# A change to a kernel

A Trainium2 kernel in Tile for eight cores. Each change is traced through the code before it is run; then its result is given, and at the end why.

## The inputs

From the reference program:

~~~python
kernel_name = 'mk_adaln_d1_jaxref_r4_c55e5d'
_drawn_inputs = setup_float32
def setup_float32(seed: int=0):
    np.random.seed(seed)
    _w = jnp.asarray
    def _L0_attn_setup():
        import jax, jax.numpy as jnp
        import numpy as np
        B, T = (4, 512)
        D_MODEL = 256
        N_HEADS = 8
        HEAD_DIM = 64
        KV_LRANK = 64
        def _orthogonalize_per_head(w):
            chunks = w.reshape(N_HEADS, HEAD_DIM, D_MODEL)
            def ns(m):
                A = m @ m.T
                Bm = 1.5 * jnp.eye(HEAD_DIM, dtype=m.dtype) - 0.5 * A
                return Bm @ m
            return jax.vmap(ns)(chunks).reshape(w.shape)
        key = jax.random.key(0)
        ks = jax.random.split(key, 6)
        def lin(k, out_dim, in_dim):
            bound = 1.0 / np.sqrt(in_dim)
            return jax.random.uniform(k, (out_dim, in_dim), jnp.float32, -bound, bound)
        Wq = _orthogonalize_per_head(lin(ks[0], N_HEADS * HEAD_DIM, D_MODEL))
        return {'x': jax.random.normal(ks[1], (B, T, D_MODEL), jnp.float32), 'Wq': Wq, 'Wkv_down': lin(ks[2], KV_LRANK, D_MODEL), 'Wk_up': lin(ks[3], N_HEADS * HEAD_DIM, KV_LRANK), 'Wv_up': lin(ks[4], N_HEADS * HEAD_DIM, KV_LRANK), 'Wo': lin(ks[5], D_MODEL, N_HEADS * HEAD_DIM)}
    _L0_attn_in = _L0_attn_setup()
    def _L0_ffn_setup():
        import jax, jax.numpy as jnp
        import numpy as np
        R = 64
        key = jax.random.key(0)
        k1, k2, k3 = jax.random.split(key, 3)
        B, S, D_IN, D_OUT = (8, 1024, 256, 256)
        x = jax.random.normal(k1, (B, S, D_IN), dtype=jnp.float32)
        weight = jax.random.normal(k2, (D_OUT, D_IN), dtype=jnp.float32) * (1.0 / np.sqrt(D_IN))
        disha = jax.random.normal(k3, (R, D_OUT), dtype=jnp.float32) * 0.01
        return {'x': x, 'weight': weight, 'disha': disha}
    _L0_ffn_in = _L0_ffn_setup()
    _L0_c = _w((lambda *s: np.random.randn(*s).astype(np.float32) * 0.05)(16, 256))
    _L0_wmod = _w((lambda *s: np.random.randn(*s).astype(np.float32) * 0.05)(256, 6 * 256) * 256 ** (-0.5))
    _d = {'L0_attn_x': _L0_attn_in['x'], 'L0_attn_Wq': _L0_attn_in['Wq'], 'L0_attn_Wkv_down': _L0_attn_in['Wkv_down'], 'L0_attn_Wk_up': _L0_attn_in['Wk_up'], 'L0_attn_Wv_up': _L0_attn_in['Wv_up'], 'L0_attn_Wo': _L0_attn_in['Wo'], 'L0_ffn_weight': _L0_ffn_in['weight'], 'L0_ffn_disha': _L0_ffn_in['disha'], 'L0_c': _L0_c, 'L0_wmod': _L0_wmod}
    _x0 = _d['L0_attn_x']
    _d['L0_attn_x'] = jax.random.normal(jax.random.fold_in(jax.random.key(0), 1), (16, 1024, 256), dtype=_x0.dtype)
    del _x0
    return _d
def setup_float32(seed=0):
    import zlib
    import numpy as np
    out = dict(_drawn_inputs(seed))
    spreads = {}
    factors = {'L0_attn_Wq': 8.0,
     'L0_attn_Wkv_down': 8.0,
     'L0_attn_Wk_up': 8.0,
     'L0_attn_Wv_up': 8.0,
     'L0_attn_Wo': 8.0,
     'L0_ffn_weight': 5.997,
     'L0_ffn_disha': 37.496}
    for name, (base, spread) in spreads.items():
        noise = np.random.default_rng([zlib.crc32(name.encode()), seed]).standard_normal(out[name].shape)
        drawn = base * np.exp(spread * noise) if base else spread * noise
        out[name] = jnp.asarray(drawn.astype(out[name].dtype))
    for name, factor in factors.items():
        out[name] = (out[name] * factor).astype(out[name].dtype)
    return out
def setup_inputs():
    return {k: jnp.asarray(v).astype(jnp.bfloat16) for k, v in setup_float32(0).items()}
~~~

## The kernel

This version passes the check below.

~~~python
import concourse.tile as tile
from concourse import bass, mybir
from concourse.libnrt import (
    PhysicalAddress,
    get_dma_mask_from_physical,
    logical_to_physical_core_id,
)
from concourse.masks import make_identity
F32 = mybir.dt.float32
F16 = mybir.dt.float16
BF = mybir.dt.bfloat16
ACT = mybir.ActivationFunctionType
ALU = mybir.AluOpType
AX = mybir.AxisListType
ENG = mybir.EngineType
N_B = 2
EPS = 1e-5
def input_shard_spec():
    eight = ("core_a", "core_b", "hbm")
    return {
        "L0_attn_x": (eight, None, None),
        "L0_c": (eight, None),
    }
def kernel(tc, ins, outs):
    nc = tc.nc
    x = ins["L0_attn_x"]
    out = outs[0]
    with (
        tc.sbuf_pool(name="const", bufs=1) as const,
        tc.sbuf_pool(name="work", bufs=2) as work,
        tc.psum_pool(name="mx", bufs=2) as mxp,
        tc.psum_pool(name="sp", bufs=1) as sp,
        tc.psum_pool(name="acc", bufs=2) as accp,
    ):
        _body(tc, nc, ins, x, out, const, work, mxp, sp, accp)
def _body(tc, nc, ins, x, out, const, work, mxp, sp, accp):
    V, S, G, T = nc.vector, nc.scalar, nc.gpsimd, nc.tensor
    sbank = [sp.tile([128, 512], F32, name=f"sbank{h}") for h in range(2)]
    def ring():
        return mxp.tile([128, 2, 512], F32, tag="mx", name="mx")
    def acc(shape, dt=F32):
        return accp.tile(shape, dt, tag="acc", name="acc")
    warm = const.tile([128, 512], F16, name="warm")
    V.memset(warm[:], 0.0)
    def keep_warm(n, cols=512):
        t = ring()
        for _ in range(n):
            T.matmul(
                t[:, 0, 0:cols], lhsT=warm[:, 0:128], rhs=warm[:, 0:cols],
                start=True, stop=True,
            )
    xs = [const.tile([128, 4, 256], BF, name=f"x_{f}") for f in range(4)]
    def load_x(f, half=None):
        b, qh = divmod(f, 2)
        ts = slice(0, 4) if half is None else slice(half * 2, half * 2 + 2)
        nc.sync.dma_start(
            xs[f][:, ts],
            x[b, qh * 512 : (qh + 1) * 512, :].rearrange("(p t) d -> p t d", t=4)[:, ts],
        )
    cT = const.tile([128, 2, N_B], BF, name="cT")
    with nc.allow_non_contiguous_dma(reason="512 values of c, transposed"):
        for b in range(N_B):
            nc.scalar.dma_start(
                cT[:, :, b], ins["L0_c"][b, :].rearrange("(k p) -> p k", p=128)
            )
    S.preload_act_table_set("natural_log_exp_and_others")
    load_x(0, 0)
    load_x(0, 1)
    load_x(1)
    wmod = const.tile([128, 2, 1536], BF, name="wmod")
    wmod_v = ins["L0_wmod"].rearrange("(k p) n -> p k n", p=128)
    nc.sync.dma_start(wmod[:, :, 0:512], wmod_v[:, :, 0:512])
    wd = const.tile([64, 256], BF, name="wd")
    nc.sync.dma_start(wd[:], ins["L0_attn_Wkv_down"][:, :])
    wq = const.tile([128, 4, 256], BF, name="wq")
    nc.sync.dma_start(wq[:], ins["L0_attn_Wq"].rearrange("(k p) n -> p k n", p=128))
    wk = const.tile([128, 4, 64], BF, name="wk")
    nc.sync.dma_start(wk[:], ins["L0_attn_Wk_up"].rearrange("(k p) n -> p k n", p=128))
    load_x(2)
    load_x(3)
    nc.sync.dma_start(wmod[:, :, 512:1536], wmod_v[:, :, 512:1536])
    wo = const.tile([128, 2, 512], BF, name="wo")
    nc.sync.dma_start(wo[:], ins["L0_attn_Wo"].rearrange("(k p) n -> p k n", p=128))
    wv = const.tile([128, 4, 64], BF, name="wv")
    nc.sync.dma_start(wv[:], ins["L0_attn_Wv_up"].rearrange("(k p) n -> p k n", p=128))
    wf = const.tile([128, 2, 256], BF, name="wf")
    nc.sync.dma_start(wf[:], ins["L0_ffn_weight"].rearrange("(k p) n -> p k n", p=128))
    dish = const.tile([128, 256], BF, name="dish")
    for i in range(2):
        nc.sync.dma_start(dish[i * 64 : (i + 1) * 64, :], ins["L0_ffn_disha"][:, :])
    idf = const.tile([128, 128], F32, name="idf")
    make_identity(nc, idf[:])
    id16 = const.tile([128, 128], F16, name="id16")
    G.tensor_copy(id16[:], idf[:])
    idb = const.tile([128, 128], BF, name="idb")
    G.tensor_copy(idb[:], idf[:])
    ones = const.tile([128, 128], F16, name="ones")
    G.memset(ones[:], 0.0)
    G.memset(ones[0:1, :], 16.0)
    G.memset(ones[64:65, :], 16.0)
    N_M = 2
    mrow = []
    m16 = []
    for i in range(N_M):
        t = const.tile([128, 512], F16, name=f"mrow{i}")
        G.memset(t[:], 0.0)
        mrow.append(t)
        t = const.tile([128, 32], F16, name=f"m16_{i}")
        G.memset(t[:], 0.0)
        m16.append(t)
    def stats(src, mv, k):
        st = work.tile([128, 6], F32, tag="bnst", name="bnst", bufs=4)
        V.bn_stats(st[:], src)
        V.bn_aggr(mv[:, k, :], st[:])
    def rstd_of(mv, rs, ks):
        ln = work.tile([128, 8], F32, tag="lnv", name="lnv")
        S.activation(ln[:, ks], mv[:, ks, 1], ACT.Ln, bias=eps_t[:, 0:1])
        S.activation(rs[:, ks], ln[:, ks], ACT.Exp, scale=-0.5)
    eps_t = const.tile([128, 1], F32, name="eps_t")
    V.memset(eps_t[:], EPS)
    xn = [None, None]
    lnst = {}
    def ln1_alloc(b):
        mv = work.tile([128, 8, 2], F32, tag="mv1", name="mv1")
        rs = work.tile([128, 8], F32, tag="rs1", name="rs1")
        nb = work.tile([128, 8], F32, tag="nb1", name="nb1")
        lnst[b] = mv, rs, nb
    def xn_alloc(b):
        xn[b] = work.tile([128, 8, 256], F16, tag="xn", name="xn", bufs=1)
    bn_ = {}
    def ln1_bn(b, k):
        bn_[(b, k)] = work.tile([128, 6], F32, tag="bnst", name="bnst", bufs=4)
        V.bn_stats(bn_[(b, k)][:], xs[b * 2 + k // 4][:, k % 4, :])
    def ln1_ag(b, k):
        V.bn_aggr(lnst[b][0][:, k, :], bn_[(b, k)][:])
    def ln1_rs(b, half):
        mv, rs, nb = lnst[b]
        rstd_of(mv, rs, slice(half * 4, half * 4 + 4))
    def ln1_nb(b, half):
        mv, rs, nb = lnst[b]
        ks = slice(half * 4, half * 4 + 4)
        V.scalar_tensor_tensor(
            nb[:, ks], mv[:, ks, 0], -1.0, rs[:, ks], ALU.mult, ALU.mult
        )
    def ln1_norm(b, half, on_act, which=(0, 1, 2, 3)):
        mv, rs, nb = lnst[b]
        for i in which:
            k = half * 4 + i
            src = xs[b * 2 + half][:, i, :]
            if i in on_act:
                S.activation(
                    xn[b][:, k, :], src, ACT.Identity,
                    scale=rs[:, k : k + 1], bias=nb[:, k : k + 1],
                )
            else:
                V.tensor_scalar(
                    xn[b][:, k, :], src, mv[:, k, 0:1], rs[:, k : k + 1],
                    ALU.subtract, ALU.mult,
                )
    sil = const.tile([128, 2, N_B], F32, name="sil")
    sil_b = const.tile([128, 3, 2, N_B], BF, name="sil_b")
    modT = const.tile([128, 4, 2, N_B], F32, name="modT")
    gate = const.tile([128, 2, N_B, 256], F32, name="gate")
    sl_ = {}
    def silu_1():
        e = work.tile([128, 2, N_B], F32, tag="ce", name="ce", bufs=1)
        sl_["e"] = e
        V.tensor_scalar_max(e[:], cT[:], -80.0)
        S.activation(e[:], e[:], ACT.Exp, scale=-1.0)
    def silu_2():
        V.tensor_scalar_add(sl_["e"][:], sl_["e"][:], 1.0)
    def silu_3():
        V.reciprocal(sl_["e"][:], sl_["e"][:])
    def silu_4():
        V.tensor_mul(sil[:], cT[:], sl_["e"][:])
    rem = work.tile([128, 2, N_B], F32, tag="crem", name="crem", bufs=1)
    def silu_5():
        V.tensor_copy(sil_b[:, 0], sil[:])
    def silu_6():
        V.tensor_sub(rem[:], sil[:], sil_b[:, 0])
    def silu_7():
        V.tensor_copy(sil_b[:, 1], rem[:])
    def silu_8():
        V.tensor_sub(rem[:], rem[:], sil_b[:, 1])
        V.tensor_copy(sil_b[:, 2], rem[:])
        G.tensor_copy(rep[:], sil_b[:].unsqueeze(4).to_broadcast([128, 3, 2, N_B, 128]))
    rep = work.tile([128, 3, 2, N_B, 128], BF, tag="x1b", name="silrep", bufs=1)
    def modulation_T(js):
        ps = acc([128, 2, 2, N_B])
        for i, j in enumerate(js):
            blk = (0, 1, 3, 4)[j]
            for c in range(2):
                n = 0
                for k in range(2):
                    for s in range(2):
                        T.matmul(
                            ps[:, i, c, :],
                            lhsT=wmod[:, k, blk * 256 + c * 128 : blk * 256 + (c + 1) * 128],
                            rhs=sil_b[:, s, k, :],
                            start=n == 0, stop=n == 3,
                        )
                        n += 1
        for i, j in enumerate(js):
            V.tensor_scalar_add(modT[:, j], ps[:, i], float(j % 2))
    scratch = []
    def gates(b, j):
        ps = acc([128, 256])
        blk = (2, 5)[j]
        n = 0
        for k in range(2):
            for s in range(3):
                T.matmul(
                    ps[:], lhsT=rep[:, s, k, b, :],
                    rhs=wmod[:, k, blk * 256 : (blk + 1) * 256],
                    start=n == 0, stop=n == 5,
                )
                n += 1
        if not scratch:
            scratch.append(work.tile([128, 4, 256], F32, tag="xn", name="scr", bufs=1))
        g = scratch[0][:, j, :]
        S.copy(g, ps[:])
        pos = work.tile([128, 256], F32, tag="oT", name="gpos")
        neg = work.tile([128, 256], F32, tag="oT", name="gneg")
        G.tensor_scalar_max(pos[:], g, 0.25)
        G.tensor_scalar_min(neg[:], g, -0.25)
        G.tensor_scalar(g, g, 0.0, None, ALU.is_ge)
        G.tensor_sub(pos[:], pos[:], neg[:])
        G.tensor_mul(pos[:], pos[:], g)
        G.tensor_add(gate[:, j, b, :], pos[:], neg[:])
    wdT = const.tile([128, 2, 128], F16, name="wdT")
    A = const.tile([128, 2, 4, 2, 64], F16, name="A")
    Bg = [const.tile([128, 4, 256], F16, name=f"Bg{b}") for b in range(N_B)]
    sbrow = [const.tile([128, 256], F32, name=f"sbrow{b}") for b in range(N_B)]
    avg = const.tile([128, 128], F16, name="avg")
    G.memset(avg[:], 1.0 / 256.0)
    W2g = [const.tile([128, 2, 256], F16, name=f"W2g{b}") for b in range(N_B)]
    def weights_q():
        ps = acc([128, 2, 64], BF)
        for k in range(2):
            T.transpose(ps[:, k, :], wd[:, k * 128 : (k + 1) * 128], idb[0:64, 0:64])
        for i in range(2):
            V.tensor_copy(wdT[:, :, i * 64 : (i + 1) * 64], ps[:])
    def weights_A():
        for h in range(2):
            pa = ring()
            for c in range(2):
                for p in range(4):
                    T.matmul(
                        pa[:, h, c * 256 + p * 64 : c * 256 + (p + 1) * 64],
                        lhsT=wq[h * 64 : (h + 1) * 64, p, c * 128 : (c + 1) * 128],
                        rhs=wk[h * 64 : (h + 1) * 64, p, :],
                        start=True, stop=True,
                    )
            src = pa[:, h, :].rearrange("d (c p r) -> d c p r", c=2, p=4)
            if h == 0:
                V.tensor_scalar_mul(A[:, :, :, h, :], src, 0.125)
            else:
                S.mul(A[:, :, :, h, :], src, 0.125)
    woT = const.tile([128, 4, 256], BF, name="woT")
    W2 = const.tile([128, 2, 256], F32, name="W2")
    Bw = {}
    def w_oT(half):
        ps = acc([128, 2, 256], BF)
        for j in range(2):
            for o in range(2):
                T.transpose(
                    ps[:, j, o * 128 : (o + 1) * 128],
                    wo[:, o, (half * 2 + j) * 128 : (half * 2 + j + 1) * 128],
                    idb[:],
                )
        S.copy(woT[:, half * 2 : half * 2 + 2, :], ps[:])
    def w_2():
        ps = acc([128, 2, 256], BF)
        for c in range(2):
            for o in range(2):
                T.transpose(
                    ps[:, c, o * 128 : (o + 1) * 128],
                    wf[:, o, c * 128 : (c + 1) * 128], idb[:],
                )
        S.copy(W2[:], ps[:])
        G.tensor_tensor(
            W2[:], W2[:], dish[:].unsqueeze(1).to_broadcast([128, 2, 256]), ALU.add
        )
    def w_B(half):
        if half == 0:
            Bw[0] = const.tile([128, 4, 256], F16, name="Bw")
        pb = acc([128, 2, 256])
        for j in range(2):
            p = half * 2 + j
            for h in range(2):
                hs = slice(h * 64, (h + 1) * 64)
                T.matmul(
                    pb[hs, j, :],
                    lhsT=wv[hs, p, :], rhs=woT[hs, p, :], start=True, stop=True,
                )
        S.copy(Bw[0][:, half * 2 : half * 2 + 2, :], pb[:])
    def w_Bg(b):
        for half in range(2):
            hs = slice(half * 2, half * 2 + 2)
            G.tensor_tensor(
                Bg[b][:, hs], Bw[0][:, hs],
                gate[:, 0, b, :].unsqueeze(1).to_broadcast([128, 2, 256]), ALU.mult,
            )
    wg_ = {}
    def w_f0(b):
        wg = work.tile([128, 2, 256], F32, tag="x1h", name="wg", bufs=1)
        wg_[b] = wg
        G.tensor_tensor(
            wg[:], W2[:],
            gate[:, 1, b, :].unsqueeze(1).to_broadcast([128, 2, 256]), ALU.mult,
        )
        w16 = work.tile([128, 2, 256], F16, tag="w16", name="w16", bufs=1)
        G.tensor_copy(w16[:], wg[:])
        rep2 = work.tile([128, 2, 128], F16, tag="sbrep", name="sbrep", bufs=1)
        G.tensor_copy(rep2[:], modT[:, 2, :, b].unsqueeze(2).to_broadcast([128, 2, 128]))
        for c in range(2):
            G.tensor_scalar(
                wg[:, c, :], wg[:, c, :], modT[:, 3, c, b : b + 1], None, ALU.mult
            )
        w16c = work.tile([128, 2, 256], F16, tag="w16c", name="w16c", bufs=1)
        G.tensor_copy(w16c[:], wg[:])
        wg_[b] = wg, w16, rep2, w16c
    def w_f1(b):
        wg, w16, rep2, w16c = wg_[b]
        ps = acc([128, 2, 256])
        for c in range(2):
            T.matmul(
                ps[:, 0, :], lhsT=rep2[:, c, :], rhs=w16[:, c, :],
                start=c == 0, stop=c == 1,
            )
        for c in range(2):
            T.matmul(
                ps[:, 1, :], lhsT=avg[:], rhs=w16c[:, c, :], start=c == 0, stop=c == 1
            )
        S.copy(sbrow[b][:], ps[:, 0, :])
        cm = scratch[0][:, 2, :]
        S.copy(cm, ps[:, 1, :])
        G.tensor_tensor(
            W2g[b][:], wg[:], cm.unsqueeze(1).to_broadcast([128, 2, 256]), ALU.subtract
        )
    hT, latd, lat16, latn = {}, {}, {}, {}
    hps = {}
    def hT_mm(b, half, c, ks=(0, 1, 2, 3), first=False):
        if b not in hT:
            hT[b] = work.tile([128, 2, 1024], F16, tag="hT", name="hT")
        if (b, half, c) not in hps:
            if b == 0:
                hps[(b, half, c)] = sbank[c][:].bitcast(F16)[:, 0:512]
            else:
                hps[(b, half, c)] = acc([128, 512], F16)[:]
        for k in ks:
            T.transpose(
                hps[(b, half, c)][:, k * 128 : (k + 1) * 128],
                xn[b][:, half * 4 + k, c * 128 : (c + 1) * 128], id16[:],
            )
    def hT_out(b, half, c, on_dve):
        o = hT[b][:, c, half * 512 : (half + 1) * 512]
        if on_dve:
            V.tensor_scalar(
                o, hps[(b, half, c)], modT[:, 1, c, b : b + 1],
                modT[:, 0, c, b : b + 1], ALU.mult, ALU.add,
            )
        else:
            S.activation(
                o, hps[(b, half, c)], ACT.Identity,
                scale=modT[:, 1, c, b : b + 1], bias=modT[:, 0, c, b : b + 1],
            )
    def prep_hT(b, half):
        for c in range(2):
            hT_mm(b, half, c)
        for c in range(2):
            hT_out(b, half, c, False)
    lf = {}
    lps = {}
    def lat_mm(b, th):
        if th == 0:
            lat16[b] = work.tile([128, 1024], F16, tag="lat16", name="lat16")
            lf[b] = work.tile([128, 1024], F32, tag="x1", name="lf")
        sl = slice(th * 512, (th + 1) * 512)
        lps[(b, th)] = acc([128, 512])
        for c in range(2):
            T.matmul(
                lps[(b, th)][:], lhsT=wdT[:, c, :], rhs=hT[b][:, c, sl],
                start=c == 0, stop=c == 1,
            )
    def lat_out(b, th, on_dve):
        sl = slice(th * 512, (th + 1) * 512)
        if on_dve:
            V.tensor_scalar_mul(lat16[b][:, sl], lps[(b, th)][:], 1.0 / 16.0)
        else:
            S.mul(lat16[b][:, sl], lps[(b, th)][:], 1.0 / 16.0)
    def lat_f(b, th):
        S.copy(lf[b][:, th * 512 : (th + 1) * 512], lps[(b, th)][:])
    def prep_lat(b, th):
        lat_mm(b, th)
        lat_out(b, th, False)
        lat_f(b, th)
    def prep_diff(b):
        d = work.tile([128, 1024], F16, tag="latd", name="latd")
        latd[b] = d
        eff = work.tile([128, 128], F32, tag="eff", name="eff", bufs=1)
        for c in range(8):
            sl = slice(c * 128, (c + 1) * 128)
            if c == 0:
                G.tensor_copy(d[:, sl], lf[b][:, sl])
                G.tensor_copy(eff[:], d[:, sl])
                continue
            G.tensor_sub(d[:, sl], lf[b][:, sl], eff[:])
            if c < 7:
                G.tensor_add(eff[:], eff[:], d[:, sl])
    def prep_latn(b):
        ln = work.tile([128, 8, 65], F16, tag="latn", name="latn")
        latn[b] = ln
        ps = acc([128, 8, 64])
        for k in range(8):
            for c in range(2):
                T.matmul(
                    ps[:, k, :], lhsT=hT[b][:, c, k * 128 : (k + 1) * 128],
                    rhs=wdT[:, c, 0:64], start=c == 0, stop=c == 1,
                )
        G.memset(ln[:, :, 64:65], 1.0)
        S.copy(ln[:, :, 0:64], ps[:])
    units = [(b, qh, p) for b in range(N_B) for qh in range(2) for p in range(4)]
    NU = len(units)
    qT, mp, P, O = {}, {}, {}, {}
    On = {}
    mt = {}
    HS = (slice(0, 64), slice(64, 128))
    def is_half(u):
        return u >= NU - 4
    def half_of(u):
        k = u - (NU - 4)
        return (k % 2) * 2, (k // 2) * 2
    def on_view(u, h):
        b, qh, p = units[u]
        o = On[(b, qh)]
        if is_half(u):
            p0, t0 = half_of(u)
            return o[:, t0 : t0 + 2, p0 * 2 : p0 * 2 + 4, :].rearrange(
                "q t (i h) r -> q h i t r", h=2
            )[:, h]
        return o[:, :, p * 2 + h, :]
    def o_view(u, o):
        if is_half(u):
            return o.rearrange("q (i t) r -> q i t r", i=2)
        return o
    def rc_view(u, r):
        if is_half(u):
            return r.rearrange("q (i t) -> q i t", i=2).unsqueeze(3).to_broadcast(
                [128, 2, 2, 64]
            )
        return r.unsqueeze(2).to_broadcast([128, 4, 64])
    def q_proj(u):
        b, qh, p = units[u]
        ps = acc([128, 512])
        parts = [(p, 0, 512)]
        if is_half(u):
            p0, t0 = half_of(u)
            parts = [(p0, t0 * 128, 256), (p0 + 1, t0 * 128, 256)]
        for i, (pp, q0, n) in enumerate(parts):
            for c in range(2):
                T.matmul(
                    ps[:, i * n : (i + 1) * n],
                    lhsT=A[:, c, pp, :, :].rearrange("d h r -> d (h r)"),
                    rhs=hT[b][:, c, qh * 512 + q0 : qh * 512 + q0 + n],
                    start=c == 0, stop=c == 1,
                )
        q = work.tile([128, 512], F16, tag="qT", name="qT", bufs=8)
        S.copy(q[:], ps[:])
        qT[u] = q
    def max_mm(u, i, h):
        b, qh, p = units[u]
        t, kh = i % 4, i // 4
        if (u, i) not in mt:
            mt[(u, i)] = mxp.tile([128, 2, 512], F32, tag="mx", name="mx")
        T.matmul(
            mt[(u, i)][:, h, :], lhsT=qT[u][HS[h], t * 128 : (t + 1) * 128],
            rhs=lat16[b][HS[h], kh * 512 : (kh + 1) * 512], start=True, stop=True,
        )
    def max_red(u, i):
        t, kh = i % 4, i // 4
        if i == 0:
            mp[u] = work.tile([128, 2, 2, 4], F32, tag="mp", name="mp", bufs=3)
        V.tensor_reduce(mp[u][:, kh, :, t], mt.pop((u, i))[:], AX.X, ALU.max, negate=True)
    def max_out(u):
        m = m16[u % N_M]
        V.tensor_tensor(
            m[:].rearrange("p (t e) -> p e t", e=8)[:, 0:2],
            mp[u][:, 0], mp[u][:, 1], ALU.min,
        )
    def max_rows(u):
        m = m16[u % N_M]
        mT = work.tile([128, 32], F16, tag="mT", name="mT", bufs=3)
        V.transpose(mT[:], m[:])
        for h in range(2):
            nc.sync.dma_start(
                mrow[u % N_M][h * 64 : h * 64 + 1, :].rearrange(
                    "o (n i) -> o n i", n=16
                ),
                mT[:].rearrange("(n e) i -> e n i", e=8)[h],
            )
    def m_add(u, h):
        T.matmul(
            sbank[h][:], lhsT=ones[HS[h], :], rhs=mrow[u % N_M][HS[h], :],
            start=True, stop=False, skip_group_check=True,
        )
    def st_mm(u, c, h):
        b, qh, p = units[u]
        hs = HS[h]
        if c == 0:
            if h == 0:
                P[u] = work.tile([128, 8, 2, 512], F16, tag="P", name="P", bufs=2)
        T.matmul(
            sbank[h][:].rearrange("k (b t i) -> k b t i", b=4, t=4),
            lhsT=latd[b][hs, c * 128 : (c + 1) * 128],
            rhs=qT[u][hs, :].rearrange("r (t b i) -> r b t i", t=4, b=4),
            start=False, stop=True, skip_group_check=True,
        )
    def st_exp(u, c, h):
        S.activation(
            P[u][:, c, h, :].rearrange("k (t b i) -> k b t i", t=4, b=4),
            sbank[h][:].rearrange("k (b t i) -> k b t i", b=4, t=4), ACT.Exp,
        )
    def p_tile(u, ks, c, h, t):
        return P[u][ks, c, h, t * 128 : (t + 1) * 128]
    def av_mm(u, half, ts):
        b, qh, p = units[u]
        if half == 0 and 0 in ts:
            O[u] = [acc([128, 4, 65]) for h in range(2)]
        for t in ts:
            for c in range(8):
                for h in (half, 1 - half):
                    ks = HS[h ^ half]
                    T.matmul(
                        O[u][h][:, t, :], lhsT=p_tile(u, ks, c, h, t),
                        rhs=latn[b][ks, c, :],
                        start=half == 0 and c == 0 and t == 0,
                        stop=half == 1 and c == 7, skip_group_check=True,
                    )
    O_last = []
    def warm_o(n):
        for _ in range(n):
            T.matmul(
                O_last[0][:, 0, 260:512], lhsT=warm[:, 0:128], rhs=warm[:, 0:252],
                start=False, stop=True, skip_group_check=True,
            )
    def av_stream(u, cs):
        b, qh, p = units[u]
        if 0 in cs:
            t = ring()
            O_last.append(t)
            O[u] = [t[:, h, 0:260].rearrange("q (t r) -> q t r", t=4) for h in range(2)]
        for c in cs:
            for h in range(2):
                for t in range(4):
                    T.matmul(
                        O[u][h][:, t, :], lhsT=p_tile(u, slice(0, 128), c, h, t),
                        rhs=latn[b][:, c, :],
                        start=c == 0 and t == 0, stop=c == 7, skip_group_check=True,
                    )
    of_ = {}
    def o_copy(u, h):
        if h == 0:
            of_[u] = work.tile([128, 2, 4, 65], F32, tag="of", name="of")
        S.copy(of_[u][:, h], O[u][h][:])
    def o_norm(u):
        b, qh, p = units[u]
        if p == 0:
            On[(b, qh)] = work.tile([128, 4, 8, 64], F16, tag="On", name="On")
        rc = work.tile([128, 2, 4], F32, tag="rc", name="rc")
        V.reciprocal(rc[:], of_[u][:, :, :, 64])
        for h in range(2):
            G.tensor_tensor(
                on_view(u, h), o_view(u, of_[u][:, h, :, 0:64]), rc_view(u, rc[:, h]),
                ALU.mult,
            )
    def o_direct(u):
        b, qh, p = units[u]
        rc = work.tile([128, 2, 4], F32, tag="rc", name="rc")
        for h in range(2):
            V.reciprocal(rc[:, h], O[u][h][:, :, 64])
        for h in range(2):
            V.tensor_tensor(
                on_view(u, h), o_view(u, O[u][h][:, :, 0:64]), rc_view(u, rc[:, h]),
                ALU.mult,
            )
    def o_last(u):
        b, qh, p = units[u]
        p0, t0 = half_of(u)
        v = O_last[0][:, :, 0:260].rearrange("q h (i t r) -> q t i h r", i=2, t=2)
        rc = work.tile([128, 2, 2, 2], F32, tag="rc", name="rc")
        for tt in range(2):
            V.reciprocal(rc[:, tt], v[:, tt, :, :, 64])
        for tt in range(2):
            V.tensor_tensor(
                On[(b, qh)][:, t0 + tt, p0 * 2 : p0 * 2 + 4, :].rearrange(
                    "q (i h) r -> q i h r", i=2
                ),
                v[:, tt, :, :, 0:64],
                rc[:, tt].unsqueeze(3).to_broadcast([128, 2, 2, 64]), ALU.mult,
            )
    outsb = {}
    gbuf = [const.tile([128, 7, 4, 256], BF, name=f"gbuf{f}") for f in range(4)]
    oT, x1, x1h, x1b, x1T, mv2, rs2 = {}, {}, {}, {}, {}, {}, {}
    def ph_tr(f, tt, on_dve=False, in_ring=False):
        b, qh = divmod(f, 2)
        if in_ring:
            ps = ring()[:, 0, :].bitcast(F16).rearrange("q (j p i) -> q j p i", j=2, p=4)
        else:
            ps = acc([128, 2, 4, 128], F16)[:]
        for j in range(2):
            for p in range(4):
                T.transpose(
                    ps[:, j, p, :],
                    On[(b, qh)][:, tt * 2 + j, p * 2 : p * 2 + 2, :].rearrange(
                        "q h r -> q (h r)"
                    ),
                    id16[:],
                )
        oT[(f, tt)] = work.tile([128, 2, 4, 128], F16, tag="oT", name="oT")
        if on_dve:
            V.tensor_copy(oT[(f, tt)][:], ps)
            return
        S.copy(oT[(f, tt)][:, 0], ps[:, 0])
        after.append(lambda: V.tensor_copy(oT[(f, tt)][:, 1], ps[:, 1]))
    after = []
    def ph_op(f, t, ps=None, later=False):
        b, qh = divmod(f, 2)
        if t == 0:
            x1h[f] = work.tile([128, 4, 256], F16, tag="x1h", name="x1h", bufs=1)
            x1b[f] = work.tile([128, 4, 256], F32, tag="x1b", name="x1b", bufs=1)
            mv2[f] = work.tile([128, 8, 2], F32, tag="mv2", name="mv2")
            rs2[f] = work.tile([128, 8], F32, tag="rs2", name="rs2")
        po = acc([128, 256])[:] if ps is None else ps
        if not later:
            T.matmul(po, lhsT=idb[:], rhs=xs[f][:, t, :], start=True, stop=False)
        for p in range(4):
            T.matmul(
                po, lhsT=oT[(f, t // 2)][:, t % 2, p, :], rhs=Bg[b][:, p, :],
                start=later and p == 0, stop=p == 3,
            )
        if not later:
            S.copy(x1h[f][:, t, :], po)
            G.tensor_tensor(x1b[f][:, t, :], x1h[f][:, t, :], sbrow[b][:], ALU.add)
    def ph_add(f, t, po):
        b = f // 2
        V.tensor_tensor(x1h[f][:, t, :], po, xs[f][:, t, :], ALU.add)
        G.tensor_tensor(x1b[f][:, t, :], x1h[f][:, t, :], sbrow[b][:], ALU.add)
    def ph_op2(f, ts):
        r = ring()
        for j, t in enumerate(ts):
            ph_op(f, t, r[:, j, 0:256], True)
        for j, t in enumerate(ts):
            ph_add(f, t, r[:, j, 0:256])
    def ph_xt2(f, ts):
        r = ring()
        n = len(ts)
        ps = r[:, 0, :].bitcast(F16).rearrange("q (c i) -> q c i", c=2)[:, :, 0 : n * 128]
        if f not in x1T:
            x1T[f] = work.tile([128, 2, 512], F16, tag="x1T", name="x1T", bufs=1)
        for c in range(2):
            for i, t in enumerate(ts):
                T.transpose(
                    ps[:, c, i * 128 : (i + 1) * 128],
                    x1h[f][:, t, c * 128 : (c + 1) * 128], id16[:],
                )
        V.tensor_copy(x1T[f][:, :, ts[0] * 128 : (ts[-1] + 1) * 128], ps)
    def ph_ff2(f, ts):
        r = ring()
        b = f // 2
        if f not in outsb:
            outsb[f] = (
                xs[0] if f == 3
                else work.tile([128, 4, 256], BF, tag="ob", name="ob", bufs=3)
            )
        for i, t in enumerate(ts):
            pf = r[:, i // 2, (i % 2) * 256 : (i % 2 + 1) * 256]
            for c in range(2):
                T.matmul(
                    pf, lhsT=x1T[f][:, c, t * 128 : (t + 1) * 128],
                    rhs=W2g[b][:, c, :], start=c == 0, stop=c == 1,
                )
        for i, t in enumerate(ts):
            pf = r[:, i // 2, (i % 2) * 256 : (i % 2 + 1) * 256]
            V.scalar_tensor_tensor(
                outsb[f][:, t, :], pf, rs2[f][:, t : t + 1], x1b[f][:, t, :],
                ALU.mult, ALU.add,
            )
    def ph_st(f, ts, split=False):
        for t in ts:
            st = work.tile([128, 6], F32, tag="bnst", name="bnst", bufs=4)
            V.bn_stats(st[:], x1h[f][:, t, :])
            st_[(f, t)] = st
        if split:
            return
        ph_ag(f, ts)
    def ph_ag(f, ts):
        for t in ts:
            V.bn_aggr(mv2[f][:, t, :], st_[(f, t)][:])
    st_ = {}
    def ph_rs(f, tts):
        rstd_of(mv2[f], rs2[f], slice(tts[0] * 2, tts[-1] * 2 + 2))
    def ph_xt(f, tts=(0, 1)):
        n = len(tts)
        ps = acc([128, 2, n * 256], F16)
        for c in range(2):
            for i in range(2 * n):
                T.transpose(
                    ps[:, c, i * 128 : (i + 1) * 128],
                    x1h[f][:, tts[0] * 2 + i, c * 128 : (c + 1) * 128], id16[:],
                )
        if f not in x1T:
            x1T[f] = work.tile([128, 2, 512], F16, tag="x1T", name="x1T", bufs=1)
        cs = slice(tts[0] * 256, tts[0] * 256 + n * 256)
        if n == 1:
            S.copy(x1T[f][:, :, cs], ps[:])
            return
        S.copy(x1T[f][:, 0, cs], ps[:, 0])
        after.append(lambda: V.tensor_copy(x1T[f][:, 1, cs], ps[:, 1]))
    def ph_ff(f, tt):
        b, qh = divmod(f, 2)
        if tt == 0:
            outsb[f] = work.tile([128, 4, 256], BF, tag="ob", name="ob", bufs=3)
        pf = acc([128, 2, 256])
        for j in range(2):
            t = tt * 2 + j
            for c in range(2):
                T.matmul(
                    pf[:, j, :], lhsT=x1T[f][:, c, t * 128 : (t + 1) * 128],
                    rhs=W2g[b][:, c, :], start=c == 0, stop=c == 1,
                )
        for j in range(2):
            t = tt * 2 + j
            V.scalar_tensor_tensor(
                outsb[f][:, t, :], pf[:, j, :], rs2[f][:, t : t + 1], x1b[f][:, t, :],
                ALU.mult, ALU.add,
            )
    L = {}
    def lp_tr():
        ps = acc([128, 2, 2, 128], F16)
        for j in range(2):
            for p in range(2):
                T.transpose(
                    ps[:, j, p, :],
                    On[(1, 1)][:, 2 + j, p * 2 : p * 2 + 2, :].rearrange(
                        "q h r -> q (h r)"
                    ),
                    id16[:],
                )
        oT[(3, 1)] = work.tile([128, 2, 4, 128], F16, tag="oT", name="oT")
        V.tensor_copy(oT[(3, 1)][:, :, 0:2, :], ps[:])
    def lp_op(t, p):
        T.matmul(
            L["po"][:, t % 2, 0:256], lhsT=oT[(3, 1)][:, t % 2, p, :],
            rhs=Bg[1][:, p, :], start=False, stop=p == 3, skip_group_check=True,
        )
    def lp_x():
        L["po"] = ring()
        for t in (2, 3):
            T.matmul(
                L["po"][:, t % 2, 0:256], lhsT=idb[:], rhs=xs[3][:, t, :],
                start=True, stop=False, skip_group_check=True,
            )
    def lp_ops():
        for t in (2, 3):
            for p in range(2):
                lp_op(t, p)
    def last_phase(cc):
        f, b, qh = 3, 1, 1
        po = L["po"]
        def tr(t):
            ps = acc([128, 2, 128], F16)
            for i in range(2):
                T.transpose(
                    ps[:, i, :],
                    On[(b, qh)][:, t, 4 + i * 2 : 6 + i * 2, :].rearrange(
                        "q h r -> q (h r)"
                    ),
                    id16[:],
                )
            (S.copy if t == 3 else V.tensor_copy)(oT[(3, 1)][:, t % 2, 2:4, :], ps[:])
        def x1(t):
            S.copy(x1h[f][:, t, :], po[:, t % 2, 0:256])
            G.tensor_tensor(x1b[f][:, t, :], x1h[f][:, t, :], sbrow[b][:], ALU.add)
        def xt(t):
            ps = sbank[t % 2][:].bitcast(F16)[:, 0:256].rearrange("q (c i) -> q c i", c=2)
            for c in range(2):
                T.transpose(ps[:, c, :], x1h[f][:, t, c * 128 : (c + 1) * 128], id16[:])
            (S.copy if t == 2 else V.tensor_copy)(
                x1T[f][:, :, t * 128 : (t + 1) * 128], ps
            )
        def ff(t):
            pf = acc([128, 256])
            for c in range(2):
                T.matmul(
                    pf[:], lhsT=x1T[f][:, c, t * 128 : (t + 1) * 128],
                    rhs=W2g[b][:, c, :], start=c == 0, stop=c == 1,
                )
            V.scalar_tensor_tensor(
                outsb[f][:, t, :], pf[:], rs2[f][:, t : t + 1],
                x1b[f][:, t, :], ALU.mult, ALU.add,
            )
        tr(2)
        tr(3)
        for t in (2, 3):
            for p in (2, 3):
                lp_op(t, p)
        keep_warm(1, 512)
        x1(2)
        x1(3)
        ph_st(3, (2,))
        ph_st(3, (3,))
        xt(2)
        rstd_of(mv2[f], rs2[f], slice(2, 3))
        xt(3)
        rstd_of(mv2[f], rs2[f], slice(3, 4))
        ff(2)
        exchange(cc, 5, (4,))
        ff(3)
        exchange(cc, 6, (5, 6))
    pieces = [(0, 0, 4), (1, 0, 4), (2, 0, 2), (2, 2, 2), (3, 0, 2), (3, 2, 1), (3, 3, 1)]
    def exchange(cc, send_i, store_is, part=None):
        def logical(arm, r):
            return logical_to_physical_core_id(
                arm.logical - arm.logical % 8 + r,
                arm.node_id_4 if hasattr(arm, "node_id_4") else 0,
                trn_type="TRN2",
            )
        for arm in tc.SwitchCoreId([ENG.Pool, ENG.SP], n=128):
            me = arm.logical % 8
            if me and send_i is not None:
                f, t0, nt = pieces[send_i]
                dst = logical(arm, 0)
                pa = PhysicalAddress.from_phys(dst, node_id=arm.pa.node_id)
                cc.remote_dma(
                    gbuf[f][:, me - 1, t0 : t0 + nt], outsb[f][:, t0 : t0 + nt],
                    remote_sem=cc.sems[send_i], local_sem=cc.sems[len(pieces)], pid=pa.pnc, routing_id=pa.rid,
                    dma_engine_mask=get_dma_mask_from_physical(arm.pa.phys, dst),
                )
                if send_i == len(pieces) - 1:
                    n = bin(get_dma_mask_from_physical(arm.pa.phys, dst)).count("1")
                    cc.wait_inc(
                        cc.sems[len(pieces)], n * len(pieces),
                        acquire_for_writing=[outsb[i][:] for i in range(4)],
                        block_collective=True,
                    )
            if not me:
                if send_i == 0:
                    cc.wait_entry_barrier(synchronizes=[gbuf[0][:]])
                for i in store_is:
                    f, t0, nt = pieces[i]
                    ts = slice(t0, t0 + nt)
                    view = out.rearrange("(r b) (q p t) d -> b q p r t d", b=N_B, q=2, t=4)[
                        f // 2, f % 2
                    ]
                    total = 0
                    for k in range(1, 8):
                        mask = get_dma_mask_from_physical(logical(arm, k), arm.pa.phys)
                        total += bin(mask).count("1")
                    if part == 0:
                        nc.sync.dma_start(view[:, 0, ts], outsb[f][:, ts])
                    if part != 1:
                        cc.wait_inc(cc.sems[i], total, acquire=[gbuf[f][:, :, ts]])
                    lo, hi = (0, 7) if part is None else ((0, 3), (3, 7))[part]
                    if part is None:
                        nc.sync.dma_start(view[:, 0, ts], outsb[f][:, ts])
                    nc.sync.dma_start(
                        view[:, 1 + lo : 1 + hi, ts].rearrange("p r t d -> p r (t d)"),
                        gbuf[f][:, lo:hi, ts].rearrange("p r t d -> p r (t d)"),
                    )
    LAG = 13
    misc = {}
    def at(g, f, *args):
        misc.setdefault(g, []).append((f, args))
    def slot(u, c):
        return LAG + 8 * u + c
    with tc.collective(
        replica_groups=[list(range(8))], shared_outs=[g[:] for g in gbuf],
        sems=len(pieces) + 1,
    ) as cc:
        def startup():
            ln1_alloc(0)
            xn_alloc(0)
            keep_warm(10)
            for k in range(4):
                ln1_bn(0, k)
            silu_1()
            for k in range(4):
                ln1_ag(0, k)
            ln1_rs(0, 0)
            silu_2()
            silu_3()
            silu_4()
            silu_5()
            ln1_nb(0, 0)
            ln1_norm(0, 0, (2, 3), (2, 3))
            silu_6()
            ln1_norm(0, 0, (), (0,))
            silu_7()
            ln1_norm(0, 0, (), (1,))
            weights_q()
            ln1_bn(0, 4)
            ln1_bn(0, 5)
            keep_warm(2)
            for c in range(2):
                hT_mm(0, 0, c, (0, 1))
            modulation_T((0, 1))
            for c in range(2):
                hT_mm(0, 0, c, (2, 3))
            ln1_bn(0, 6)
            hT_out(0, 0, 1, False)
            hT_out(0, 0, 0, True)
            weights_A()
            lat_mm(0, 0)
            ln1_bn(0, 7)
            for k in range(4, 8):
                ln1_ag(0, k)
            ln1_rs(0, 1)
            q_proj(0)
            lat_out(0, 0, True)
            ln1_nb(0, 1)
            ln1_norm(0, 1, (), (0, 1))
            ln1_norm(0, 1, (2, 3), (2, 3))
            ln1_alloc(1)
        def half1(k):
            if k == 0:
                for c in range(2):
                    hT_mm(0, 1, c)
                for c in range(2):
                    hT_out(0, 1, c, False)
                lat_f(0, 0)
            else:
                lat_mm(0, 1)
                lat_out(0, 1, False)
                lat_f(0, 1)
                prep_diff(0)
        def bn1(*ks):
            for k in ks:
                ln1_bn(1, k)
        def ag1(*ks):
            for k in ks:
                ln1_ag(1, k)
        at(0, bn1, 0)
        at(1, half1, 0)
        at(1, ag1, 0)
        at(1, bn1, 1)
        at(2, half1, 1)
        at(2, ag1, 1)
        at(2, bn1, 2)
        at(3, q_proj, 1)
        at(3, prep_latn, 0)
        at(3, ag1, 2)
        at(3, bn1, 3)
        at(4, q_proj, 2)
        at(4, q_proj, 3)
        at(4, ag1, 3)
        at(4, ln1_rs, 1, 0)
        at(4, xn_alloc, 1)
        at(4, bn1, 4, 5)
        at(5, ln1_nb, 1, 0)
        at(5, ln1_norm, 1, 0, (0, 1), (0, 1))
        at(5, ag1, 4, 5)
        at(5, bn1, 6, 7)
        at(6, ag1, 6, 7)
        at(6, ln1_norm, 1, 0, (2, 3), (2, 3))
        at(6, ln1_rs, 1, 1)
        at(7, ln1_nb, 1, 1)
        at(7, silu_8)
        at(8, prep_hT, 1, 0)
        at(8, ln1_norm, 1, 1, (0, 1), (0, 1))
        at(9, ln1_norm, 1, 1, (2, 3), (2, 3))
        at(7, q_proj, 4)
        at(10, prep_lat, 1, 0)
        at(11, prep_hT, 1, 1)
        at(12, prep_lat, 1, 1)
        at(12, prep_diff, 1)
        at(slot(0, 2), prep_latn, 1)
        at(slot(0, 3), q_proj, 5)
        at(slot(0, 4), q_proj, 6)
        at(slot(0, 5), q_proj, 7)
        at(slot(0, 6), gates, 0, 0)
        at(slot(0, 7), gates, 0, 1)
        at(slot(1, 5), w_oT, 0)
        at(slot(1, 6), w_oT, 1)
        at(slot(1, 7), w_2)
        at(slot(1, 7), modulation_T, (2, 3))
        at(slot(2, 5), w_B, 0)
        at(slot(2, 6), w_B, 1)
        at(slot(2, 6), w_Bg, 0)
        at(slot(2, 7), gates, 1, 0)
        at(slot(2, 7), w_f0, 0)
        at(slot(3, 5), gates, 1, 1)
        at(slot(3, 6), w_f1, 0)
        at(slot(3, 6), w_Bg, 1)
        at(slot(3, 7), w_f0, 1)
        at(slot(4, 7), w_f1, 1)
        for u, u0, c0 in zip(
            range(8, NU), (4, 4, 6, 7, 8, 8, 11, 12), (5, 6, 7, 6, 6, 7, 6, 6)
        ):
            at(slot(u0, c0), q_proj, u)
        for f, v, ops, ff in (
            (0, 5, ((5, 7), (6, 5), (6, 6), (6, 6)), ((7, 7), (8, 5))),
            (1, 9, ((9, 7), (10, 5), (10, 6), (10, 7)), ((11, 7), (12, 5))),
        ):
            at(slot(v, 5), ph_tr, f, 0)
            at(slot(v, 6), ph_tr, f, 1)
            for t in range(4):
                at(slot(*ops[t]), ph_op, f, t)
                g = slot(*ops[t]) + 1 + (ops[t] == ops[t - 1])
                at(g, ph_st, f, (t,), True)
                at(g + 1, ph_ag, f, (t,))
            at(slot(v + 2, 2), ph_rs, f, (0, 1))
            at(slot(v + 2, 5), ph_xt, f)
            at(slot(*ff[0]), ph_ff, f, 0)
            at(slot(*ff[1]), ph_ff, f, 1)
            at(slot(*ff[1]), exchange, cc, f, ())
            at(slot(v + 5, 0), exchange, cc, None, (f,), 0)
            at(slot(v + 6, 0), exchange, cc, None, (f,), 1)
        at(slot(13, 5), ph_tr, 2, 0)
        at(slot(13, 6), ph_op, 2, 0)
        at(slot(13, 7), ph_op, 2, 1)
        at(slot(14, 0), ph_st, 2, (0, 1))
        at(slot(14, 3), ph_tr, 2, 1, True, True)
        at(slot(14, 4), ph_op2, 2, (2,))
        at(slot(14, 4), ph_st, 2, (2,))
        at(slot(14, 5), ph_op2, 2, (3,))
        at(slot(14, 5), ph_tr, 3, 0, True)
        at(slot(14, 5), ph_st, 2, (3,))
        at(slot(14, 6), ph_xt2, 2, (0, 1, 2, 3))
        at(slot(14, 6), ph_rs, 2, (0, 1))
        at(slot(14, 7), ph_ff2, 2, (0, 1))
        at(slot(14, 7), exchange, cc, 2, ())
        at(slot(14, 7), ph_ff2, 2, (2, 3))
        at(slot(14, 7), exchange, cc, 3, ())
        at(slot(15, 0), ph_op2, 3, (0, 1))
        at(slot(15, 0), ph_st, 3, (0, 1))
        at(slot(15, 1), ph_xt2, 3, (0, 1))
        at(slot(15, 2), ph_rs, 3, (0,))
        at(slot(15, 5), ph_ff2, 3, (0, 1))
        at(slot(15, 5), exchange, cc, 4, (2, 3))
        at(slot(15, 6), lp_tr)
        at(slot(15, 6), lp_x)
        with tc.manual_schedule(engines={ENG.PE, ENG.Activation, ENG.DVE, ENG.SP}):
            startup()
            for g in range(LAG + NU * 8):
                m = divmod(g, 8) if g < NU * 8 else None
                st = divmod(g - LAG, 8) if g >= LAG else None
                u, c = st or (0, 0)
                if u and c in (1, 2):
                    av_mm(u - 1, 0, (c * 2 - 2, c * 2 - 1))
                if st and c == 0:
                    m_add(u, 0)
                    if m:
                        max_mm(*m, 1)
                    st_mm(u, c, 0)
                    m_add(u, 1)
                    st_exp(u, c, 0)
                    if m:
                        max_mm(*m, 0)
                    st_mm(u, c, 1)
                else:
                    if st:
                        st_mm(u, c, 0)
                    if m:
                        max_mm(*m, 1)
                    if st:
                        st_exp(u, c, 0)
                        st_mm(u, c, 1)
                    if m:
                        max_mm(*m, 0)
                if m:
                    max_red(*m)
                    if m[1] == 0 and m[0]:
                        max_out(m[0] - 1)
                    if m[1] == 1 and m[0]:
                        max_rows(m[0] - 1)
                    if g == NU * 8 - 1:
                        max_out(NU - 1)
                        max_rows(NU - 1)
                if st:
                    st_exp(u, c, 1)
                if u and c in (3, 4):
                    av_mm(u - 1, 1, (c * 2 - 6, c * 2 - 5))
                    if c == 4 and u < NU - 2:
                        o_copy(u - 1, 0)
                    if c == 4 and u >= NU - 2:
                        o_direct(u - 1)
                if u and c == 5 and u < NU - 2:
                    o_copy(u - 1, 1)
                if u and c == 6 and u < NU - 2:
                    o_norm(u - 1)
                if u == NU - 1 and c:
                    av_stream(u, (c - 1,))
                todo = after[:]
                del after[:]
                for f in todo:
                    f()
                for f, args in misc.get(g, ()):
                    f(*args)
            av_stream(NU - 1, (7,))
            lp_ops()
            o_last(NU - 1)
            last_phase(cc)
~~~

## The check

Each version is built for the chip and then run in the instruction-level simulator with its race detector on. The run must end, and the outputs must be finite and agree with the reference within bounds. A version can fail by a data race, a semaphore race, a deadlock, NaN or inf, wrong values, a read of memory that it has not written, or a refusal by the build. The simulator fills memory that was never written with NaN and refuses most reads of bytes that still belong to an earlier tile. Tile gives a tile its slot at its first write; tiles of one tag take their slots in the order in which the code first writes them, while other ready work may be reordered; a deadlock over slots is found when the kernel is built.

## Change 1, to the kernel above

~~~diff
--- before.py
+++ after.py
@@ -558,6 +558,19 @@
                         rhs=latn[b][:, c, :],
                         start=c == 0 and t == 0, stop=c == 7, skip_group_check=True,
                     )
+    def av_half(u, c, hi):
+        b, qh, p = units[u]
+        if u not in O:
+            t = ring()
+            O_last.append(t)
+            O[u] = [t[:, h, 0:260].rearrange("q (t r) -> q t r", t=4) for h in range(2)]
+        ks = HS[1] if hi else HS[0]
+        for h in range(2):
+            for t in range(4):
+                T.matmul(
+                    O[u][h][:, t, :], lhsT=p_tile(u, ks, c, h, t), rhs=latn[b][ks, c, :],
+                    start=c == 0 and t == 0 and hi, stop=False, skip_group_check=True,
+                )
     of_ = {}
     def o_copy(u, h):
         if h == 0:
@@ -1064,8 +1077,13 @@
                     if m:
                         max_mm(*m, 1)
                     if st:
+                        last = u == NU - 1
+                        if last:
+                            av_half(u, c - 1, True)
                         st_exp(u, c, 0)
                         st_mm(u, c, 1)
+                        if last:
+                            av_half(u, c - 1, False)
                     if m:
                         max_mm(*m, 0)
                 if m:
@@ -1089,8 +1107,6 @@
                     o_copy(u - 1, 1)
                 if u and c == 6 and u < NU - 2:
                     o_norm(u - 1)
-                if u == NU - 1 and c:
-                    av_stream(u, (c - 1,))
                 todo = after[:]
                 del after[:]
                 for f in todo:
~~~

### Trace

1. The diff, hunk by hunk.
 - Hunk 1 adds `av_half(u, c, hi)`. It takes a `ring()` tile (tag "mx", two banks), sets `O[u]` and `O_last`, and issues 8 matmuls per call on partitions 64:128 or 0:64 of `P[u]` and `latn[b]`.
 - Hunk 2 sets `last = u == NU - 1`. It issues `av_half(u, c - 1, True)` before `st_exp(u, c, 0)` and `av_half(u, c - 1, False)` after `st_mm(u, c, 1)`.
 - Hunk 3 removes `if u == NU - 1 and c: av_stream(u, (c - 1,))`.
 - The closing `av_stream(NU - 1, (7,))` stays.

2. Loop arithmetic. `NU` is 16 and `LAG` is 13, so unit 15 runs g = 133..140. There `g < NU * 8` (128) is false, so `m` is None and no `max_mm` interleaves. The c = 0 trip takes the other branch. The else branch sees c = 1..7, so `av_half` handles chunks 0..6, each with hi and lo. Chunk 7 follows in `av_stream`, which skips its own allocation because `0 in cs` is false and finds `O[15]` under the same name. Every chunk is summed once over all 128 rows.

3. Is any P or latn byte read before it is written? On trip c = 1, hi reads `P[15][64:128, 0, h, ...]`. Both `st_exp(15, 0, 0)` and `st_exp(15, 0, 1)` are issued in trip c = 0. A middle trip, c = 4, reads chunk 3, written in trip 3. The last, c = 7, reads chunk 6. `latn[1]` comes from `prep_latn` at slot(0, 2). Those writers close the question.

4. Are the operands legal? `lhsT` is 64 partitions by 128 columns and `rhs` is 64 by 65. Both start at partition 0 or both at 64, and both are F16. The output is `t[:, h, 0:260]`, 260 fp32 inside one 512-fp32 bank. The shapes agree.

5. Does the accumulation start correctly? For chunk 0 with hi, t = 0, the start flag clears the written bits of bank h over all four quadrants, since M = 128. Columns of t = 1..3 then find clear bits and overwrite. The lo call has start False and adds. Heads 0 and 1 lie in separate banks, so neither clear harms the other. On the chip `stop=False` changes nothing, because the Trainium skill's PSUM page says the last flag has no observable effect on hardware; `av_stream` sets it for chunk 7 anyway. The sums would be right if every write lands.

6. Does the ring order change? Trip c = 0 ends with the `ph_op2` ring. The O tile's first write moves ahead within trip 1, but still precedes the `ph_xt2` ring at slot(15, 1). The "mx" first-write order is therefore the same: `ph_op2`, O, `ph_xt2`, `ph_ff2`, `lp_x`, `keep_warm`. Does writing O early in trip 1 wait on something issued later on PE? Its slot needs an older tile's readers, which are DVE reads issued in earlier trips (`ph_ff2` of phase 2, or `ph_add`). No cycle appears.

7. What waits went with the removed block? `av_stream` ran after both exps of the trip and after `av_mm`. Its successor reads only earlier chunks, as step 3 shows, so the data dependences remain.

8. Which rows of the array write which bank? The old call used all 128 rows. The new hi call uses rows 64:128 and lo uses rows 0:64, both into bank h of the O tile, on all 128 output partitions. These are two row tiles writing one bank in all four quadrants. The Trainium skill's PSUM page says that different row tiles may not access one bank at the same time, that software must synchronise them, and that such writes raise the collision error or give wrong sums. Tile gives two TensorE instructions queue order only, and that is not enough across row tiles.

9. Does a wait order hi before lo? The PE order in trip c = 2, after `av_mm(14, 0, (2, 3))`, is: `st_mm(15,2,0)` on rows 0:64; hi of chunk 1 (bank 0 four times, bank 1 four times); `st_mm(15,2,1)` on rows 64:128; lo of chunk 1 (bank 0 four times, bank 1 four times). `st_mm(15,2,1)` waits for `st_exp(15,1,1)`, which needed only `st_mm(15,1,1)`, issued before this hi. The lo call reads the same exps that hi already needed. No semaphore therefore says that hi has completed when lo issues. The intervening `st_mm` shares hi's rows, not lo's, so lo can run beside it.

10. Does a wait order lo of one chunk before hi of the next? In trip 3, `st_mm(15,3,0)` waits for `st_exp(15,2,0)`, which needed `st_mm(15,2,0)`, before lo of chunk 1. Hi of chunk 2 also needs `st_exp(15,2,1)`, which needed `st_mm(15,2,1)`, still before lo of chunk 1. This pair is unordered as well.

11. Could in-order matmul starts save it? The TensorE page says matmuls start and end in program order, and a 512-column `st_mm` stands between, so physical overlap on the same bank may be small. That is spacing, not synchronisation, and different row groups are described there as concurrent.

12. Does the existing `av_mm` share the pattern? For half 0 it uses `ks = HS[h ^ half]`: bank 0 from rows 0:64, bank 1 from rows 64:128. The swap occurs in half 1 at c = 3. By then `st_mm(u,3,0)` has waited for `st_exp(u,2,0)`, which waited for `st_mm(u,2,0)`, issued after the last half-0 matmul. In-order completion makes that a true ordering. `w_B` mixes row tiles in one bank, but in different quadrants (`pb[hs, j, :]`). `st_mm` and `m_add` keep one row tile per bank. The new code lacks each of these closures.

13. Weighing. Data, slots, shapes and flags hold. The one fault is the pair of row tiles writing the same bank and quadrants with no wait between, first met in trip c = 1 of unit 15 between hi and lo of chunk 0. It is present on every schedule because PE order is fixed by `manual_schedule`. The forecast is a report of unordered PSUM writes. The remaining doubt is whether the spacing by `st_mm` is counted as order.

Verdict before the run: it fails with a data race (chance of passing: 27 in 100).

### Result

The version failed with a data race.

~~~text
concourse.bass_interp.WorkerRaceCondition: Worker process crashed during simulation: 2 (exit code 1), 3 (exit code 1), 4 (exit code 1), 5 (exit code 1), 6 (exit code 1), 7 (exit code 1), 8 (exit code 1)
Worker 2 raised bass_rust.PsumBankConflict: PSUM bank conflict (core 1): PE WRITE(mx_4771) and the earlier PE WRITE(mx_4771) both use PSUM bank 2, partitions 0-31, and nothing orders them: the earlier instruction is PE instruction #5510 and engine PE is only synchronized with PE instructions through #5420. PSUM collision: two Tensor Engine matmuls from different row tiles (stationary operands at SBUF partitions 64 and 0, tiling mode 64x128) write the same PSUM bank quadrant (partitions 0-127 and 0-127) without ordering. The PE array runs different row tiles of one tiling mode concurrently; on  [cut]
Prior Instruction I-4775 :  PE Matmult out=[dt.float32@mx_4771_set+195:[[1024, 128], [1, 65]]] in=[dt.float16@latn_587_set+33280:[[520, 64], [1, 65]], dt.float16@P_4690_set+524672:[[8192, 64], [1, 128]]] start_tensor_calc=False stop_tensor_calc=False tile_size=(64, 128) tile_position=(64, 0) ldweights=False  layer=timed_kernel
Current Instruction I-4782 :  PE Matmult out=[dt.float32@mx_4771_set:[[1024, 128], [1, 65]]] in=[dt.float16@latn_587_set:[[520, 64], [1, 65]], dt.float16@P_4690_set:[[8192, 64], [1, 128]]] start_tensor_calc=False stop_tensor_calc=False tile_size=(64, 128) tile_position=(0, 0) ldweights=False  layer=timed_kernel
Prior Instruction Traceback:
File "kernel.py", line 35, in kernel
_body(tc, nc, ins, x, out, const, work, mxp, sp, accp)
File "kernel.py", line 1082, in _body
av_half(u, c - 1, True)
File "kernel.py", line 570, in av_half
T.matmul(
~~~

## Trying a fix

Steps 8 and 9 found this. The message's `mx_4771` is the O tile: I-4775 (stationary partition 64) is the high call, I-4782 (partition 0) the low one, chunk 0, head 0, bank 2; PE is synchronised only through #5420, before #5510. Splitting by head, keeping all rows, removes the row tiles.

~~~diff
--- before.py
+++ after.py
@@ -565,11 +565,11 @@
             O_last.append(t)
             O[u] = [t[:, h, 0:260].rearrange("q (t r) -> q t r", t=4) for h in range(2)]
-        ks = HS[1] if hi else HS[0]
-        for h in range(2):
-            for t in range(4):
-                T.matmul(
-                    O[u][h][:, t, :], lhsT=p_tile(u, ks, c, h, t), rhs=latn[b][ks, c, :],
-                    start=c == 0 and t == 0 and hi, stop=False, skip_group_check=True,
-                )
+        h = 0 if hi else 1
+        for t in range(4):
+            T.matmul(
+                O[u][h][:, t, :], lhsT=p_tile(u, slice(0, 128), c, h, t),
+                rhs=latn[b][:, c, :],
+                start=c == 0 and t == 0, stop=False, skip_group_check=True,
+            )
     of_ = {}
     def o_copy(u, h):
~~~

Each call now writes one bank with all 128 rows, and the later calls and the closing `av_stream` use that same full tile, so queue order suffices. Both call sites around `st_exp` stay. Each head clears its own bank at chunk 0, and chunks 0 to 6 plus 7 are summed once. The remaining risk is the earlier first write of O in the "mx" ring, but its order against `ph_op2` and `ph_xt2` is unchanged. Chance of passing: 93 in 100.

The patched version passed the check.

The run confirms that nothing that the patch keeps of change 1 fails the check: the early first write of O and both call sites around `st_exp` hold. It was not run on a chip. The patch cures the fault, because no bank of the O tile is written from two row tiles any more. It gives up the split into row halves: each call now takes one head over all 128 rows.

## Why change 1 failed

The rule is on the Trainium skill's PSUM page: different row tiles may not write one bank and quadrant at the same time, and software must synchronise them. Tile gives two TensorE instructions queue order only, which is not enough between row tiles. Before the change, `av_stream` read `slice(0, 128)`, one row tile for every write.

The page forbids the overlap on the chip, with errors or wrong sums. Yet matmuls start and end in order, and a 512-column `st_mm` on hi's own rows stands between the pair, so a real collision is unclear and was not run.

The trace in hindsight. Steps 8 and 9 decided it, and step 13 named the very pair, hi and lo of chunk 0 in trip c = 1. The result settles the doubt left in steps 11 and 13: the intervening `st_mm` does not count as order for the checker. Step 10's pair, lo of one chunk against hi of the next, was not reached, so it was not run; the patched version has no such pair. Step 6, on the ring order, agrees with the pass of the patched version. So does step 5 in that each head's first matmul clears its own bank; its account of lo adding onto hi was not tested, because the patched version has no row halves. Step 12's account of `av_mm` agrees with the opening kernel, which holds the same code and passes the check.

To carry over. When matmuls from different row tiles of one tiling mode, such as the 64-row halves of a split full-height matmul, write the same PSUM bank and quadrant, check that some semaphore chain or an explicit drain proves the first tile's matmuls complete before the second tile's issue, or give each row tile its own bank, or use one row tile; a matmul standing between them in PE order is not such a wait.
